# Two-layer message-passing graph network over node and edge features

A Trainium2 kernel in raw Bass, and a series of changes to it. Each change is traced through the code, then its result is given.

The kernel has one instruction stream for each of the five engines, and every order between engines comes from a counted semaphore wait. Nodes are processed in `NCH` chunks: PE transposes and projects a chunk, the scalar engine unloads it, the scalar and vector engines split the projection into BF16 parts, the vector engine adds a Gram product to `gram_n`, and SP stores the rows. Edges are processed in `G` groups of `STEPS` = 5 steps: gpsimd gathers source rows, the vector engine builds one-hot tiles over a 128-row destination window, and PE multiplies them into messages and window sums. The sums leave through `seg_sb` and an accumulating DMA into `sums0` or `sums1`. All matmul results share the eight banks of `ps`; `flat` addresses the same banks at 512 columns each.

## The inputs

The reference program's inputs, by name, type and shape:

~~~text
x: float32 [12500, 96]
src: int32 [400000]
dst: int32 [400000]
edge_attr_4: float32 [400000, 4]
edge_attr_96: float32 [400000, 96]
L0_gnn_W_node: float32 [96, 96]
L0_gnn_b_node: float32 [96]
L0_gnn_g_node: float32 [96]
L0_gnn_beta_node: float32 [96]
L0_gnn_W_edge: float32 [4, 96]
L0_gnn_b_edge: float32 [96]
L0_gnn_g_edge: float32 [96]
L0_gnn_beta_edge: float32 [96]
L0_gnn_W_msg: float32 [288, 96]
L0_gnn_b_msg: float32 [96]
L0_gnn_g_msg: float32 [96]
L0_gnn_beta_msg: float32 [96]
L1_gnn_Wm1: float32 [192, 96]
L1_gnn_bm1: float32 [96]
L1_gnn_Wm2: float32 [96, 96]
L1_gnn_bm2: float32 [96]
L1_gnn_Wu1: float32 [192, 96]
L1_gnn_bu1: float32 [96]
L1_gnn_Wu2: float32 [96, 96]
L1_gnn_bu2: float32 [96]
~~~

## The kernel

This version passes the check below. Parts that the changes do not touch are left out, as marked.

~~~python
import concourse.bass as bass
from concourse import mybir
from contextlib import ExitStack
F32 = mybir.dt.float32
BF16 = mybir.dt.bfloat16
I32 = mybir.dt.int32
ALU = mybir.AluOpType
ACT = mybir.ActivationFunctionType
AX = mybir.AxisListType
P = 128
EPS = 1e-5
def build_gnn(nc, x, src, dst, edge4, mask, W_node, b_node, g_node, beta_node, W_edge, b_edge, g_edge,
              beta_edge, W_msg, b_msg, g_msg, beta_msg, Wm1, bm1, Wm2, bm2, Wu1, bu1, Wu2, bu2, out):
    N, C = x.shape
    E, KE = edge4.shape
    STEPS, ST = 5, 5
    TG = STEPS * ST
    GE = TG * P
    G = E // GE
    NT = 100
    NP = N // NT
    CH = 5
    NCH = NT // CH
    assert G * GE == E and NP * NT == N and NP <= P and NCH % 2 == 0
    C1 = C + 1
    STC = ST * C
    CHC = CH * C
    NR = N + P
# ... lines 29 to 34 left out
    srows = [nc.dram_tensor(f"source_rows{k}", (N, C), F32, kind="Internal").ap() for k in range(2)]
    drows = [nc.dram_tensor(f"dest_rows{k}", (NR, 3 * C), BF16, kind="Internal").ap() for k in range(2)]
    sums0 = nc.dram_tensor("sums0", (NR, C1), F32, kind="Internal").ap()
    sums1 = nc.dram_tensor("sums1", (NR, C), F32, kind="Internal").ap()
    h1_dram = nc.dram_tensor("h1_rows", (N, C), F32, kind="Internal").ap()
# ... lines 40 to 43 left out
    with ctx:
        def sb(name, shape, dt=F32):
            return ctx.enter_context(nc.sbuf_tensor(name, shape, dt))
        def sem(name):
            return ctx.enter_context(nc.semaphore(name))
# ... lines 49 to 104 left out
        ps = ctx.enter_context(nc.psum_tensor("ps", [P, 8, 512], F32))
# ... lines 106 to 115 left out
        base_cast = sem("base_cast")
        rel_ready = sem("rel_ready")
        we_ready = sem("we_ready")
        xs_in = [[sem(f"xs_in{k}{b}") for b in range(2)] for k in range(2)]
# ... lines 120 to 122 left out
        uhm_ready = [sem(f"uhm_ready{k}") for k in range(2)]
        r1_ready = [sem(f"r1_ready{k}") for k in range(2)]
        mid_ready = [sem(f"mid_ready{k}") for k in range(2)]
        low_ready = [sem(f"low_ready{k}") for k in range(2)]
        u_out = [[sem(f"u_out{k}{b}") for b in range(2)] for k in range(2)]
        v_out = [[sem(f"v_out{k}{b}") for b in range(2)] for k in range(2)]
        gram_step = sem("gram_step")
        nodegram_ready = sem("nodegram_ready")
        h_copied = sem("h_copied")
        root_wanted, root_ready = sem("root_wanted"), sem("root_ready")
        diag_ready, rows_spread, rows_ready = sem("diag_ready"), sem("rows_spread"), sem("rows_ready")
        ce_ready, ce_done, wc1_ready = sem("ce_ready"), sem("ce_done"), sem("wc1_ready")
        a_ea_in, a_eaT, a_eaT_sb, a_he, a_relu, a_bn = (sem("a_" + n) for n in
            ("ea_in", "eaT", "eaT_sb", "he", "relu", "bn"))
        a_mv, a_turn = sem("a_mv"), sem("a_turn")
        class EdgeSems:
            def __init__(self, k):
                self.rows_used = sem(f"rows_used{k}")
                self.onehot_ready = sem(f"onehot_ready{k}")
                self.onehot_used = sem(f"onehot_used{k}")
                self.T_done = sem(f"T_done{k}")
                self.T_copied = sem(f"T_copied{k}")
                self.H_relu = sem(f"H_relu{k}")
                self.P_done = sem(f"P_done{k}")
                self.win_in = sem(f"win_in{k}")
                self.win_ready = sem(f"win_ready{k}")
                self.seg_out = sem(f"seg_out{k}")
                self.added = sem(f"added{k}")
                self.turn = sem(f"turn{k}")
                if k == 0:
                    self.H_done = sem(f"H_done{k}")
                    self.h_ready = sem(f"h_ready{k}")
                    self.ld_in = sem(f"ld_in{k}")
                    self.eaT_done = sem(f"eaT_done{k}")
                    self.eaT_sb = sem(f"eaT_sb{k}")
                else:
                    self.P_out = sem(f"P_out{k}")
                    self.mask_in = [sem(f"mask_in{k}{i}") for i in range(STEPS)]
                self.idx_in = [sem(f"idx_in{k}{i}") for i in range(STEPS)]
                self.gathered = [sem(f"gathered{k}{i}") for i in range(STEPS)]
        L = (EdgeSems(0), EdgeSems(1))
        L0, L1 = L
        s_in = [sem(f"s_in{b}") for b in range(2)]
        y_scaled, y_added, z_summed = sem("y_scaled"), sem("y_added"), sem("z_summed")
        ln_own = [sem("ln_" + n) for n in ("bnd", "turn", "agg", "inv")]
        g_own = [sem("g_" + n) for n in ("bnd", "turn", "agg", "inv")]
        ln_y, ln_sq, ln_root, ln_c, ln_done = (sem("ln_" + n) for n in ("y", "sq", "root", "c", "done"))
        h1_out = [sem(f"h1_out{b}") for b in range(2)]
        f_in = [sem(f"f_in{b}") for b in range(2)]
        f_T, f_mT, f_z, f_zr, f_zT, f_zT_sb, f_o = (sem("f_" + n) for n in ("T", "mT", "z", "zr", "zT", "zT_sb", "o"))
        g_y, g_sq, g_root, g_c, g_done = (sem("g_" + n) for n in ("y", "sq", "root", "c", "done"))
        o_out = [sem(f"o_out{b}") for b in range(2)]
        VAR, ROOT, INV = 30, 31, 32
        CR = 2
        N_ZERO = 2 + sum(-(-w // 512) + 1 for w in (NT * C1, NT * C))
        N_CONST = 10
        PARAMS = []
        PARAMS += [(proj_w[0][0:C, 0:C], W_msg[0:C, :]), (proj_w[0][0:C, C:2 * C], W_msg[C:2 * C, :]),
                   (proj_w[0][0:C, 2 * C:3 * C], W_node), (proj_w[0][C:C1, 2 * C:3 * C], b_node.unsqueeze(0)),
                   (proj_w[1][0:C, 0:C], Wm1[0:C, :]), (proj_w[1][0:C, C:2 * C], Wm1[C:2 * C, :]),
                   (proj_w[1][0:C, 2 * C:3 * C], Wu1[0:C, :]), (proj_w[1][C:C1, C:2 * C], bm1.unsqueeze(0)),
                   (proj_w[1][C:C1, 2 * C:3 * C], bu1.unsqueeze(0)),
                   (wc[:, :], W_msg[2 * C:3 * C, :]), (bmsg_row[C:C1, :], b_msg.unsqueeze(0)),
                   (wm2[0:C, :], Wm2), (wm2[C:C1, :], bm2.unsqueeze(0)), (wu1b[:, :], Wu1[C:2 * C, :]),
# ... lines 187 to 189 left out
        BE, GEDGE, BEDGE, GN, BN, GM, BM = range(7)
        N_PARAMS = len(PARAMS) + TG
        block = ctx.enter_context(nc.Block())
        @block.sync
        def _(sp):
# ... lines 195 to 198 left out
                    sp.dma_start(we_rep[KE * t:KE * (t + 1), :], W_edge).then_inc(param_in, 16)
                first = dst.rearrange("(g e) -> g e", e=GE)[:, 0:1].rearrange("g a -> a g")
                sp.dma_start(base_i[:, :], first).then_inc(dst_in, 16)
            def store_chunk(k, i, b):
                c = 2 * i + b
                sp.wait_ge(uhm_ready[k], c + 1)
                sp.dma_start(srows_v[k][:, bass.ds(c * CHC, CHC)], u_st[b][:, :]).then_inc(u_out[k][b], 16)
                sp.wait_ge(low_ready[k], CR + c + 1)
                sp.dma_start(drows_v[k][:, bass.ds(c * 3 * CHC, 3 * CHC)],
                             v_st[b][:, :, :, :].rearrange("p a b c -> p (a b c)")).then_inc(v_out[k][b], 16)
            for b in range(2):
                sp.dma_start(xs[b][:, :], x_v[:, b * CHC:(b + 1) * CHC]).then_inc(xs_in[0][b], 16)
            sp.dma_start(relraw.rearrange("p (g t) -> p g t", t=TG), dst_v).then_inc(dst_in, 16)
            sp.dma_start(x_all[:, :], x_v).then_inc(xall_in, 16)
            sp.wait_ge(const_ready, 1)
            sp.dma_start(proj_w[0][C:C1, 0:2 * C], zeros[0:1, 0:2 * C]).then_inc(zero_w, 16)
            sp.dma_start(proj_w[1][C:C1, 0:C], zeros[0:1, 0:C]).then_inc(zero_w, 16)
            for k in range(2):
                sp.dma_start(drows[k][N:NR, :], zeros[:, 0:3 * C // 2].bitcast(BF16)).then_inc(zero_in, 16)
            for table, width in ((sums0, C1), (sums1, C)):
                whole = NT * width
                body = table[0:N, :].rearrange("(p j) c -> p (j c)", j=NT)
                for at in range(0, whole, 512):
                    n = min(512, whole - at)
                    sp.dma_start(body[:, at:at + n], zeros[0:NP, 0:n]).then_inc(zero_in, 16)
                sp.dma_start(table[N:NR, :], zeros[:, 0:width]).then_inc(zero_in, 16)
            with sp.Fori(0, NCH // 2 - 1) as i:
                for b in range(2):
                    sp.wait_ge(xs_T[0], 2 * i + b + 1)
                    sp.dma_start(xs[b][:, :], x_v[:, bass.ds((2 * i + 2 + b) * CHC, CHC)]).then_inc(xs_in[0][b], 16)
                    store_chunk(0, i, b)
            for b in range(2):
# ... lines 231 to 235 left out
            def load_indices(s, i, j):
                sp.dma_start(idx[:, j, :], src_v[bass.ds(i, 1), :, j * ST:(j + 1) * ST].rearrange("a p t -> (a p) t"))\
                  .then_inc(s.idx_in[j], 16)
            def first_of(i):
                return sp.value_load(dst[bass.ds(i * GE, 1)].unsqueeze(0), min_val=0, max_val=N - 1)
            def load_window(s, k, first):
                sp.dma_start(win_ld[:, :], drows[k][bass.ds(first, P), :]).then_inc(s.win_in, 16)
            def load_attributes(i):
                sp.dma_start(eas[:, :], edge4_v[bass.ds(i, 1), :, :].rearrange("a p n -> (a p) n")).then_inc(L0.ld_in, 16)
            def load_factors(i, j):
                sp.dma_start(mtile[:, j, :], mask_v[bass.ds(i, 1), :, j * STC:(j + 1) * STC].rearrange("a p n -> (a p) n"))\
                  .then_inc(L1.mask_in[j], 16)
            def layer_loads(k):
                s = L[k]
                for j in range(STEPS):
                    load_indices(s, 0, j)
                    if k == 1:
                        load_factors(0, j)
                if k == 0:
                    sp.wait_ge(a_eaT, G)
                    load_attributes(0)
                first = first_of(0)
                for b in range(2):
                    sp.wait_ge(v_out[k][b], 16 * (NCH // 2))
                sp.wait_ge(zero_in, 16 * N_ZERO)
                load_window(s, k, first)
                with sp.Fori(1, G) as i:
                    first = first_of(i)
                    sp.wait_ge(s.win_ready, i)
                    load_window(s, k, first)
                    if k == 0:
                        sp.wait_ge(L0.eaT_done, i)
                        load_attributes(i)
                    for j in range(STEPS):
                        sp.wait_ge(s.rows_used, STEPS * (i - 1) + j + 1)
                        load_indices(s, i, j)
                        if k == 1:
                            sp.wait_ge(L1.P_out, STEPS * (i - 1) + j + 1)
                            load_factors(i, j)
            layer_loads(0)
            first = first_of(0)
            sp.wait_ge(L0.eaT_done, G)
            load_attributes(0)
            sp.wait_ge(L0.win_ready, G)
            load_window(L0, 0, first)
            sp.wait_ge(L0.added, 16 * G)
            s0v = sums0[0:N, :].rearrange("(p j) c -> p (j c)", j=NT)
            for b in range(2):
                sp.dma_start(s_ch[b][:, :, :].rearrange("p a b -> p (a b)"), s0v[:, b * CH * C1:(b + 1) * CH * C1]).then_inc(s_in[b], 16)
            def store_h1(i, b):
                c = 2 * i + b
                sp.wait_ge(ln_done, c + 1)
                sp.dma_start(h1_v[:, bass.ds(c * CHC, CHC)], xs[b][:, :]).then_inc(h1_out[b], 16)
            with sp.Fori(0, NCH // 2 - 1) as i:
                for b in range(2):
# ... lines 291 to 299 left out
            first = first_of(0)
            sp.wait_ge(L1.win_ready, G)
            load_window(L1, 1, first)
            sp.wait_ge(L1.added, 16 * G)
            for b in range(2):
                sp.wait_ge(h1_out[b], 16 * (NCH // 2))
            s1v = sums1[0:N, :].rearrange("(p j) c -> p (j c)", j=NT)
            def load_final(c, b):
                sp.dma_start(xs[b][:, :], s1v[:, bass.ds(c * CHC, CHC)]).then_inc(f_in[b], 16)
                sp.dma_start(y_ch[b][:, :], h1_v[:, bass.ds(c * CHC, CHC)]).then_inc(f_in[b], 16)
            def store_final(c, b):
                sp.wait_ge(g_done, c + 1)
                sp.dma_start(out_v[:, bass.ds(c * CHC, CHC)], u_st[b][:, :]).then_inc(o_out[b], 16)
# ... lines 313 to 317 left out
                    load_final(2 * i + 2 + b, b)
            for b in range(2):
                store_final(NCH - 2 + b, b)
            for b in range(2):
                sp.wait_ge(o_out[b], 16 * (NCH // 2))
                sp.wait_ge(u_out[0][b], 16 * (NCH // 2))
                sp.wait_ge(u_out[1][b], 16 * (NCH // 2))
        @block.gpsimd
        def _(pool):
            pool.memset(zeros[:, :], 0.0).then_inc(const_ready, 1)
            pool.memset(ones[:, :], 1.0).then_inc(const_ready, 1)
            pool.iota(iota_i[:, :], pattern=[[1, P]], base=0, channel_multiplier=0).then_inc(const_ready, 1)
            pool.memset(ident[:, :], 0.0).then_inc(const_ready, 1)
            pool.memset(blockmask[:, :], 1.0).then_inc(const_ready, 1)
            for b in range(2):
                pool.memset(h_st[b][:, :, C:C1], 1.0).then_inc(const_ready, 1)
            pool.memset(hm[:, :, :, C:C1], 1.0).then_inc(const_ready, 1)
            pool.memset(rel[:, G * TG:], 0.0).then_inc(const_ready, 1)
            pool.memset(ce_lhs[:, :], 0.0).then_inc(const_ready, 1)
            pool.wait_ge(const_ready, N_CONST)
            pool.affine_select(out=ident[:, :], in_=ident[:, :], compare_op=ALU.not_equal, fill=1.0, base=0,
                               pattern=[[-1, P]], channel_multiplier=1).then_inc(const_ready, 1)
            pool.affine_select(out=blockmask[:, :], in_=blockmask[:, :], compare_op=ALU.is_ge, fill=0.0, base=0,
                               pattern=[[-KE, TG]], channel_multiplier=1).then_inc(const_ready, 1)
            pool.wait_ge(const_ready, N_CONST + 2)
            pool.affine_select(out=blockmask[:, :], in_=blockmask[:, :], compare_op=ALU.is_ge, fill=0.0, base=KE - 1,
                               pattern=[[KE, TG]], channel_multiplier=-1).then_inc(const_ready, 1)
            def add_sums(k, i):
                s = L[k]
                table, width = ((sums0, C1), (sums1, C))[k]
                first = pool.value_load(dst[bass.ds(i * GE, 1)].unsqueeze(0), min_val=0, max_val=N - 1)
                pool.wait_ge(s.added, 16 * i)
                pool.wait_ge(s.seg_out, i + 1)
                pool.wait_ge(zero_in, 16 * N_ZERO)
                pool.dma_start(table[bass.ds(first, P), :], seg_sb[:, 0:width], accum_op=ALU.add).then_inc(s.added, 16)
            def gathers(k, i):
                s = L[k]
                pool.wait_ge(s.idx_in[0], 16 * i + 16)
                pool.sem_inc(s.turn, 1)
                for j in range(STEPS):
                    if j:
                        pool.wait_ge(u_out[k][1], 16 * (NCH // 2))
                        pool.wait_ge(s.idx_in[j], 16 * i + 16)
                    for t in range(ST):
                        pool.indirect_dma_start(
                            out=grows[:, j, t * C:(t + 1) * C], out_offset=None, in_=srows[k],
                            in_offset=bass.IndirectOffsetOnAxis(ap=idx[:, j, t:t + 1], axis=0)).then_inc(s.gathered[j], 16)
            for k in range(2):
                for b in range(2):
                    pool.wait_ge(u_out[k][b], 16 * (NCH // 2))
                gathers(k, 0)
                with pool.Fori(1, G) as i:
                    gathers(k, i)
                    add_sums(k, i - 1)
                add_sums(k, G - 1)
        @block.tensor
        def _(pe):
            pe.wait_ge(const_ready, N_CONST + 3)
            pe.wait_ge(base_cast, 1)
            nc.tensor.matmul(ps[:, 7, 0:G], ones[0:1, 0:P], base_f[:, :], start=True, stop=True).then_inc(base_bc, 1)
            pe.wait_ge(param_in, 16 * N_PARAMS)
            pe.wait_ge(bias_rows, 1)
            pe.wait_ge(zero_w, 32)
            def transpose_chunk(k, c, b):
                for j in range(CH):
                    last = nc.tensor.transpose(flat[0:C, j * P:j * P + NP], xs[b][:, j * C:(j + 1) * C], ident[0:NP, 0:NP])
                last.then_inc(xs_T[k], 1)
            def project_chunk(k, c, b):
                for j in range(CH):
                    for m in range(3):
                        last = nc.tensor.matmul(ps[0:NP, 2 + 3 * b + m, j * C:(j + 1) * C], xT[b][:, j * NP:(j + 1) * NP],
                                                proj_w[k][:, m * C:(m + 1) * C], start=True, stop=True)
                last.then_inc(proj_done[k], 1)
            def chunk_products(k, i, b):
                c = 2 * i + b
                if k == 0:
                    pe.wait_ge(xs_in[0][b], 16 * (i + 1))
                else:
                    pe.wait_ge(ln_done, c + 1)
                pe.wait_ge(xT_ready[k], c)
                if k == 0:
                    pe.wait_ge(gram_step, c)
                transpose_chunk(k, c, b)
                pe.wait_ge(low_ready[k], c + 1)
                pe.wait_ge(xT_ready[k], c + 1)
                project_chunk(k, c, b)
                if k == 0:
                    pe.wait_ge(uhm_ready[0], c + 1)
                    for j in range(CH):
                        last = nc.tensor.matmul(ps[0:C, 1, 2 * P:2 * P + C1], h_st[b][:, j, 0:C], h_st[b][:, j, :],
                                                start=(j == 0), stop=(j == CH - 1))
                    last.then_inc(nodegram_ready, 1)
            pe.wait_ge(rel_ready, 1)
            with pe.Fori(0, NCH // 2) as i:
                for b in range(2):
                    chunk_products(0, i, b)
            def spread_rows(n):
                for m in range(n):
                    last = nc.tensor.matmul(ps[0:NP, 7, m * C:(m + 1) * C], ones[0:C, 0:NP], diag[:, m, :], start=True, stop=True)
                return last
            pe.wait_ge(diag_ready, 1)
            spread_rows(2).then_inc(rows_spread, 1)
            def attributes_T():
                return nc.tensor.transpose(ps[0:TG * KE, 1, P:2 * P], eas[:, :], ident[:, :])
            def edge_hidden(j, bank=4):
                for t in range(ST):
                    last = nc.tensor.matmul(flat[0:C, bank * 512 + t * P:bank * 512 + (t + 1) * P], we_blk[:, j * ST + t, :], eaT[:, :],
                                            start=True, stop=True)
                return last
            pe.wait_ge(we_ready, 1)
            with pe.Fori(0, G) as i:
# ... lines 429 to 431 left out
                for j in range(STEPS):
                    if j == 0:
                        pe.wait_ge(a_relu, STEPS * i)
                    else:
                        pe.wait_ge(a_relu, STEPS * i + j - 1)
                    edge_hidden(j, 2 + 2 * (j % 2)).then_inc(a_he, 1)
            pe.wait_ge(ce_ready, 1)
            nc.tensor.matmul(ps[0:C1, 7, 0:C], ce_lhs[:, :], wc[:, :], start=True, stop=True).then_inc(ce_done, 1)
            def onehot_T(j):
                for t in range(ST):
                    last = nc.tensor.transpose(flat[:, t * P:(t + 1) * P], onehot[:, j, t * P:(t + 1) * P], ident[:, :])
                return last
            def sum_step(j, width, gram):
                for t in range(ST):
                    first, final = j == 0 and t == 0, j == STEPS - 1 and t == ST - 1
                    last = nc.tensor.matmul(ps[:, 6, 0:width], onehot[:, j, t * P:(t + 1) * P], hm[:, j, t, 0:width],
                                            start=first, stop=final)
                    if gram:
                        last = nc.tensor.matmul(ps[0:C, 7, 0:C1], hm[:, j, t, 0:C], hm[:, j, t, :], start=first, stop=final)
                return last
            s = L0
            def T0(n, j):
                pe.wait_ge(s.onehot_ready, n + 1)
                pe.wait_ge(s.T_copied, n)
                onehot_T(j).then_inc(s.T_done, 1)
            def H0(n, j):
                pe.wait_ge(s.H_relu, n)
                edge_hidden(j).then_inc(s.H_done, 1)
            def EA0(i):
                pe.wait_ge(s.ld_in, 16 * (i + 1))
                attributes_T().then_inc(s.eaT_done, 1)
            def P0(n, j):
                pe.wait_ge(s.H_relu, n + 1)
                pe.wait_ge(s.T_copied, n + 1)
                pe.wait_ge(s.rows_used, n if j == 0 else n - 1)
                for t in range(ST):
                    o = ps[:, 2 + j % 2, t * C:(t + 1) * C]
                    nc.tensor.matmul(o, heT[:, j, t * P:(t + 1) * P], wc1[:, :], start=True, stop=False)
                    for m in range(3):
                        last = nc.tensor.matmul(o, onehotT[:, j, t * P:(t + 1) * P], win[:, m * C:(m + 1) * C],
                                                start=False, stop=(m == 2))
                last.then_inc(s.P_done, 1)
            def S0(n, j):
                pe.wait_ge(s.h_ready, n + 1)
                sum_step(j, C1, True).then_inc(s.onehot_used, 1)
            pe.sem_inc(s.onehot_used, STEPS)
            pe.wait_ge(wc1_ready, 1)
            EA0(0)
            pe.wait_ge(s.eaT_sb, 1)
            T0(0, 0)
            H0(0, 0)
            with pe.Fori(0, G) as i:
                for j in range(STEPS):
                    n = STEPS * i + j
                    if j == 0:
                        pe.wait_ge(s.win_ready, i + 1)
                    P0(n, j)
                    if j == 1:
                        pe.wait_ge(s.seg_out, i)
                    if j:
                        S0(n - 1, j - 1)
                    if j == STEPS - 1:
                        pe.wait_ge(s.eaT_sb, i + 2)
                    T0(n + 1, (j + 1) % STEPS)
                    H0(n + 1, (j + 1) % STEPS)
                    if j == STEPS - 2:
                        pe.wait_ge(s.T_copied, n + 2)
                        EA0(i + 1)
                S0(STEPS * i + STEPS - 1, STEPS - 1)
# ... lines 501 to 506 left out
            def T1(n, j):
                pe.wait_ge(s.onehot_ready, n + 1)
                pe.wait_ge(s.T_copied, n)
                onehot_T(j).then_inc(s.T_done, 1)
            def X1(n, i, j):
                pe.wait_ge(s.T_copied, n + 1)
                pe.wait_ge(s.H_relu, n if j == 0 else n - 1)
                pe.wait_ge(s.gathered[j], 16 * ST * (i + 1))
                at = (2 + 2 * (j % 2)) * 512
                for t in range(ST):
                    o = flat[0:C, at + t * P:at + (t + 1) * P]
                    for m in range(3):
                        nc.tensor.matmul(o, win[:, m * C:(m + 1) * C], onehotT[:, j, t * P:(t + 1) * P],
                                         start=(m == 0), stop=False)
                    last = nc.tensor.matmul(o, grows[:, j, t * C:(t + 1) * C], ident[:, :], start=False, stop=True)
                last.then_inc(s.rows_used, 1)
            def E1(n, j):
                pe.wait_ge(s.H_relu, n + 1)
                pe.wait_ge(s.P_out, n)
                for t in range(ST):
                    last = nc.tensor.matmul(ps[:, 7, t * C:(t + 1) * C], heT[:, j, t * P:(t + 1) * P], wm2[:, :], start=True, stop=True)
                last.then_inc(s.P_done, 1)
            def S1(n, j):
                pe.wait_ge(s.P_out, n + 1)
                sum_step(j, C, False).then_inc(s.onehot_used, 1)
            pe.sem_inc(s.onehot_used, STEPS)
            T1(0, 0)
            with pe.Fori(0, G) as i:
                for j in range(STEPS):
                    n = STEPS * i + j
                    if j == 0:
                        pe.wait_ge(s.win_ready, i + 1)
                    X1(n, i, j)
                    if j:
                        E1(n - 1, j - 1)
                    if j == 2:
                        pe.wait_ge(s.seg_out, i)
                    if j > 1:
                        S1(n - 2, j - 2)
# ... lines 546 to 549 left out
                S1(n, STEPS - 1)
            pe.wait_ge(L1.T_copied, STEPS * G + 1)
            def final_chunk(i, b):
                c = 2 * i + b
# ... lines 554 to 577 left out
        def _(act):
# ... lines 579 to 581 left out
            def copy_T(k, c, b):
                act.wait_ge(xs_T[k], c + 1)
                nc.scalar.copy(xT[b][0:C, :].rearrange("p (j n) -> p j n", j=CH),
                               flat[0:C, 0:CH * P].rearrange("p (j n) -> p j n", j=CH)[:, :, 0:NP]).then_inc(xT_ready[k], 1)
            def unload_chunk(k, i, b):
# ... lines 587 to 601 left out
                nc.scalar.copy(v_st[b][:, :, 1, :], v_r1[b][:, :].rearrange("p (a b) -> p a b", b=C)).then_inc(mid_ready[k], 1)
            act.wait_ge(const_ready, N_CONST + 3)
            with act.Fori(0, NCH // 2) as i:
                for b in range(2):
                    unload_chunk(0, i, b)
            def coefficient_root(n):
                act.wait_ge(root_wanted, n + 1)
                nc.scalar.activation(stat[:, ROOT:ROOT + 1], stat[:, VAR:VAR + 1], ACT.Sqrt).then_inc(root_ready, 1)
            coefficient_root(0)
            def attributes_copy(done, arrived, i):
                act.wait_ge(arrived, i + 1)
                nc.scalar.copy(eaT[:, :], ps[0:TG * KE, 1, P:2 * P]).then_inc(done, 1)
            def hidden_relu(j, bank=4):
                return nc.scalar.activation(heT[0:C, j, :], flat[0:C, bank * 512:bank * 512 + ST * P], ACT.Relu,
                                            bias=cols[:, BE:BE + 1])
# ... lines 617 to 624 left out
            def copy_onehot_T(s, n, j):
                act.wait_ge(s.T_done, n + 1)
                nc.scalar.copy(onehotT[:, j, :], flat[:, 0:ST * P]).then_inc(s.T_copied, 1)
            s = L0
            def HE(n, j):
                act.wait_ge(s.H_done, n + 1)
                hidden_relu(j).then_inc(s.H_relu, 1)
            attributes_copy(s.eaT_sb, s.eaT_done, 0)
            copy_onehot_T(s, 0, 0)
            HE(0, 0)
            with act.Fori(0, G) as i:
                for j in range(STEPS):
                    n = STEPS * i + j
                    act.wait_ge(s.rows_used, n + 1)
                    nc.scalar.activation(hm[:, j, :, 0:C], pre[:, j, :].rearrange("p (a b) -> p a b", b=C), ACT.Relu)\
                      .then_inc(s.h_ready, 1)
                    copy_onehot_T(s, n + 1, (j + 1) % STEPS)
                    HE(n + 1, (j + 1) % STEPS)
# ... lines 643 to 645 left out
            def norm(i, b, x_t, y_t, sq, root, cc, done):
                c = 2 * i + b
                act.wait_ge(sq, c + 1)
                nc.scalar.activation(ln_rs[b][:, :], ln_mv[b][:, :, 1], ACT.Sqrt).then_inc(root, 1)
                act.wait_ge(cc, c + 1)
                for j in range(CH):
                    last = nc.scalar.activation(x_t[b][:, j * C:(j + 1) * C], y_t[b][:, j * C:(j + 1) * C], ACT.Identity,
                                                bias=ln_nb[b][:, j:j + 1], scale=ln_rs[b][:, j:j + 1])
                last.then_inc(done, 1)
# ... lines 655 to 662 left out
            with act.Fori(0, G) as i:
                for j in range(STEPS):
                    n = STEPS * i + j
                    act.wait_ge(s.rows_used, n + 1)
                    at = (2 + 2 * (j % 2)) * 512
                    nc.scalar.activation(heT[0:C, j, :], flat[0:C, at:at + ST * P], ACT.Relu).then_inc(s.H_relu, 1)
                    copy_onehot_T(s, n + 1, (j + 1) % STEPS)
            with act.Fori(0, NCH // 2) as i:
# ... lines 671 to 681 left out
        def _(dve):
            chain = [0]
            def link(ins):
                chain[0] += 1
                ins.then_inc(link_v, 1)
                dve.wait_ge(link_v, chain[0])
# ... lines 688 to 690 left out
            for b in range(2):
                nc.vector.memset(xT[b][C:C1, :], 1.0)
            nc.vector.memset(heT[C:C1, :, :], 1.0).then_inc(bias_rows, 1)
            def col(i):
                return stat[:, i:i + 1]
            dve.wait_ge(const_ready, N_CONST + 3)
            nc.vector.tensor_copy(iota[:, :], iota_i[:, :])
            dve.wait_ge(base_cast, 2)
            dve.wait_ge(base_bc, 1)
            r3 = rel[:, 0:G * TG].rearrange("p (g t) -> p g t", t=TG)
            nc.vector.tensor_tensor(r3, r3, ps[:, 7, 0:G].unsqueeze(2).to_broadcast([P, G, TG]), ALU.subtract)\
              .then_inc(rel_ready, 1)
            dve.wait_ge(param_in, 16 * N_PARAMS)
            nc.vector.tensor_tensor(we_blk[:, :, :], we_rep[:, :].unsqueeze(1).to_broadcast([TG * KE, TG, C]),
# ... lines 705 to 707 left out
            def split_chunk(k, c, b):
                dve.wait_ge(uhm_ready[k], c + 1)
                vp = ps[0:NP, 3 + 3 * b, 0:CHC].rearrange("p (a b) -> p a b", b=C)
                r1 = v_r1[b][:, :].rearrange("p (a b) -> p a b", b=C)
                nc.vector.tensor_tensor(r1, vp, v_st[b][:, :, 0, :], ALU.subtract).then_inc(r1_ready[k], 1)
            def split_low(k, c, b):
                r1 = v_r1[b][:, :].rearrange("p (a b) -> p a b", b=C)
                dve.wait_ge(mid_ready[k], c + 1)
                nc.vector.tensor_tensor(v_st[b][:, :, 2, :], r1, v_st[b][:, :, 1, :], ALU.subtract).then_inc(low_ready[k], 1)
            with dve.Fori(0, NCH // 2) as i:
                for b in range(2):
# ... lines 719 to 723 left out
                    dve.wait_ge(nodegram_ready, c + 1)
                    nc.vector.tensor_tensor(gram_n[:, :], gram_n[:, :], ps[0:C, 1, 2 * P:2 * P + C1], ALU.add).then_inc(gram_step, 1)
            roots = [0]
            def coefficients(mean, a, c, gamma, beta):
                nc.vector.tensor_scalar(col(VAR), col(VAR), 0.0, EPS, ALU.max, ALU.add).then_inc(root_wanted, 1)
                roots[0] += 1
                dve.wait_ge(root_ready, roots[0])
                link(nc.vector.reciprocal(col(INV), col(ROOT)))
                link(nc.vector.tensor_tensor(col(a), col(INV), cols[:, gamma:gamma + 1], ALU.mult))
                link(nc.vector.tensor_tensor(col(INV), col(a), col(mean), ALU.mult))
                link(nc.vector.tensor_tensor(col(c), cols[:, beta:beta + 1], col(INV), ALU.subtract))
            def gram_coefficients(gram, count, mean, a, c, gamma, beta):
                link(nc.vector.tensor_tensor(diag[:, 0, :], gram[:, 0:C], ident[0:C, 0:C], ALU.mult))
                link(nc.vector.reduce_sum(col(VAR), diag[:, 0, :], AX.X))
                link(nc.vector.tensor_scalar(col(VAR), col(VAR), 1.0 / count, None, ALU.mult))
                link(nc.vector.tensor_scalar(col(mean), gram[:, C:C1], 1.0 / count, None, ALU.mult))
                link(nc.vector.tensor_tensor(col(INV), col(mean), col(mean), ALU.mult))
                link(nc.vector.tensor_tensor(col(VAR), col(VAR), col(INV), ALU.subtract))
                coefficients(mean, a, c, gamma, beta)
            def spread(a, c, nth):
                link(nc.vector.tensor_scalar(diag[:, 0, :], ident[0:C, 0:C], col(a), None, ALU.mult))
                nc.vector.tensor_scalar(diag[:, 1, :], ident[0:C, 0:C], col(c), None, ALU.mult).then_inc(diag_ready, 1)
                dve.wait_ge(rows_spread, nth)
                link(nc.vector.tensor_copy(rows[:, :, :].rearrange("p a b -> p (a b)"), ps[0:NP, 7, 0:2 * C]))
            dve.wait_ge(gram_step, NCH)
            gram_coefficients(gram_n, N, 0, 1, 2, GN, BN)
            spread(1, 2, 1)
# ... lines 751 to 753 left out
            def row(m, n):
                return rows[:, m, :].unsqueeze(1).to_broadcast([NP, n, C])
# ... lines 756 to 758 left out
            with dve.Fori(0, G) as i:
                for j in range(STEPS):
                    dve.wait_ge(a_relu, STEPS * i + j + 1)
                    half = ST * P // 2
                    nc.vector.bn_stats(bn_edge[:, 2 * j, :], heT[0:C, j, 0:half])
                    nc.vector.bn_stats(bn_edge[:, 2 * j + 1, :], heT[0:C, j, half:2 * half]).then_inc(a_bn, 1)
                dve.wait_ge(a_bn, STEPS * (i + 2))
                dve.sem_inc(a_turn, 1)
# ... lines 767 to 784 left out
            def make_onehot(s, n, j):
                dve.wait_ge(s.onehot_used, n + 1)
                nc.vector.tensor_tensor(onehot[:, j, :].rearrange("p (t w) -> p t w", w=P),
                                        iota[:, :].unsqueeze(1).to_broadcast([P, ST, P]),
                                        rel[:, bass.ds(n * ST, ST)].unsqueeze(2).to_broadcast([P, ST, P]),
                                        ALU.is_equal).then_inc(s.onehot_ready, 1)
            def copy_window(s, i):
                dve.wait_ge(s.win_in, 16 * (i + 1))
                nc.vector.tensor_copy(win[:, :], win_ld[:, :]).then_inc(s.win_ready, 1)
            def norm_stats(c, b, own, sq):
                bnd, turn, agg, _ = own
                for j in range(CH):
                    last = nc.vector.bn_stats(ln_bn[b][:, j, :], y_ch[b][:, j * C:(j + 1) * C])
                last.then_inc(bnd, 1)
                dve.wait_ge(bnd, c + 1)
                dve.sem_inc(turn, 1)
                for j in range(CH):
                    last = nc.vector.bn_aggr(ln_mv[b][:, j, :], ln_bn[b][:, j, :])
                last.then_inc(agg, 1)
                dve.wait_ge(agg, c + 1)
                nc.vector.tensor_scalar(ln_mv[b][:, :, 1], ln_mv[b][:, :, 1], EPS, None, ALU.add).then_inc(sq, 1)
            def norm_scale(c, b, own, root, ready):
                dve.wait_ge(root, c + 1)
                nc.vector.reciprocal(ln_rs[b][:, :], ln_rs[b][:, :]).then_inc(own[3], 1)
                dve.wait_ge(own[3], c + 1)
                nc.vector.scalar_tensor_tensor(ln_nb[b][:, :], ln_mv[b][:, :, 0], -1.0, ln_rs[b][:, :], ALU.mult, ALU.mult)\
                  .then_inc(ready, 1)
# ... lines 812 to 847 left out
            for k in range(2):
# ... lines 849 to 852 left out
                with dve.Fori(0, G) as i:
                    for j in range(STEPS):
                        n = STEPS * i + j
                        make_onehot(s, n + 2, (j + 2) % STEPS)
                        dve.wait_ge(s.P_done, n + 1)
                        if k == 0:
                            dve.wait_ge(s.gathered[j], 16 * ST * (i + 1))
                            nc.vector.tensor_tensor(pre[:, j, :], ps[:, 2 + j % 2, 0:STC], grows[:, j, :], ALU.add)\
                              .then_inc(s.rows_used, 1)
                        else:
                            dve.wait_ge(s.mask_in[j], 16 * (i + 1))
                            nc.vector.tensor_tensor(hm[:, j, :, 0:C], ps[:, 7, 0:STC].rearrange("p (a b) -> p a b", b=C),
                                                    mtile[:, j, :].rearrange("p (a b) -> p a b", b=C), ALU.mult)\
                              .then_inc(s.P_out, 1)
                    copy_window(s, i + 1)
                    dve.wait_ge(s.onehot_used, STEPS * (i + 2))
                    dve.wait_ge(s.added, 16 * i)
                    if k == 0:
                        nc.vector.tensor_copy(seg_sb[:, :], ps[:, 6, 0:C1])
                        nc.vector.tensor_tensor(gram_m[:, :], gram_m[:, :], ps[0:C, 7, 0:C1], ALU.add).then_inc(s.seg_out, 1)
                    else:
                        nc.vector.tensor_copy(seg_sb[:, 0:C], ps[:, 6, 0:C]).then_inc(s.seg_out, 1)
                if k == 0:
                    dve.wait_ge(s.seg_out, G)
                    gram_coefficients(gram_m, E, 7, 8, 9, GM, BM)
                    spread(8, 9, 2)
# ... lines 879 to 881 left out
_INS = ["x", "src", "dst", "edge_attr_4", "edge_attr_96", "L0_gnn_W_node", "L0_gnn_b_node", "L0_gnn_g_node",
# ... lines 883 to 885 left out
def kernel(**inputs):
# ... lines 887 to 891 left out
    for name in _INS:
        a = np.ascontiguousarray(inputs[name])
        arrays[f"in_{name}"] = a
        args.append(nc.dram_tensor(f"in_{name}", a.shape, mybir.dt.from_np(a.dtype), kind="ExternalInput").ap())
    out = nc.dram_tensor("out_nodes", inputs["x"].shape, F32, kind="ExternalOutput").ap()
# ... lines 897 to 900 left out
~~~

## The check

Each version is built for the chip and then run in the instruction-level simulator with its race detector on. The run must end, and the outputs must be finite and agree with the reference within bounds. A version can fail by a data race (a PSUM bank conflict among them), a semaphore race, a deadlock, NaN or inf, wrong values, a read of memory that it has not written, or a refusal by the build. The simulator fills memory that was never written with NaN and refuses most reads of bytes that still belong to an earlier tile.

## Change 1, to the kernel above

~~~diff
--- before.py
+++ after.py
@@ -1,6 +1,7 @@
 import concourse.bass as bass
 from concourse import mybir
 from contextlib import ExitStack
+from types import SimpleNamespace
 F32 = mybir.dt.float32
 BF16 = mybir.dt.bfloat16
 I32 = mybir.dt.int32
@@ -135,32 +136,15 @@
         a_ea_in, a_eaT, a_eaT_sb, a_he, a_relu, a_bn = (sem("a_" + n) for n in
             ("ea_in", "eaT", "eaT_sb", "he", "relu", "bn"))
         a_mv, a_turn = sem("a_mv"), sem("a_turn")
-        class EdgeSems:
-            def __init__(self, k):
-                self.rows_used = sem(f"rows_used{k}")
-                self.onehot_ready = sem(f"onehot_ready{k}")
-                self.onehot_used = sem(f"onehot_used{k}")
-                self.T_done = sem(f"T_done{k}")
-                self.T_copied = sem(f"T_copied{k}")
-                self.H_relu = sem(f"H_relu{k}")
-                self.P_done = sem(f"P_done{k}")
-                self.win_in = sem(f"win_in{k}")
-                self.win_ready = sem(f"win_ready{k}")
-                self.seg_out = sem(f"seg_out{k}")
-                self.added = sem(f"added{k}")
-                self.turn = sem(f"turn{k}")
-                if k == 0:
-                    self.H_done = sem(f"H_done{k}")
-                    self.h_ready = sem(f"h_ready{k}")
-                    self.ld_in = sem(f"ld_in{k}")
-                    self.eaT_done = sem(f"eaT_done{k}")
-                    self.eaT_sb = sem(f"eaT_sb{k}")
-                else:
-                    self.P_out = sem(f"P_out{k}")
-                    self.mask_in = [sem(f"mask_in{k}{i}") for i in range(STEPS)]
-                self.idx_in = [sem(f"idx_in{k}{i}") for i in range(STEPS)]
-                self.gathered = [sem(f"gathered{k}{i}") for i in range(STEPS)]
-        L = (EdgeSems(0), EdgeSems(1))
+        L = []
+        for k in range(2):
+            names = ["rows_used", "onehot_ready", "onehot_used", "T_done", "T_copied", "H_relu", "P_done", "win_in",
+                     "win_ready", "seg_out", "added", "turn"]
+            names += ["H_done", "h_ready", "ld_in", "eaT_done", "eaT_sb"] if k == 0 else ["P_out"]
+            rings = ["idx_in", "gathered"] + ["mask_in"] * k
+            s = SimpleNamespace(**{n: sem(f"{n}{k}") for n in names},
+                                **{n: [sem(f"{n}{k}{i}") for i in range(STEPS)] for n in rings})
+            L.append(s)
         L0, L1 = L
         s_in = [sem(f"s_in{b}") for b in range(2)]
         y_scaled, y_added, z_summed = sem("y_scaled"), sem("y_added"), sem("z_summed")
@@ -403,11 +387,11 @@
                 project_chunk(k, c, b)
                 if k == 0:
                     pe.wait_ge(uhm_ready[0], c + 1)
+                    pe.wait_ge(gram_step, c)
                     for j in range(CH):
                         last = nc.tensor.matmul(ps[0:C, 1, 2 * P:2 * P + C1], h_st[b][:, j, 0:C], h_st[b][:, j, :],
                                                 start=(j == 0), stop=(j == CH - 1))
                     last.then_inc(nodegram_ready, 1)
-            pe.wait_ge(rel_ready, 1)
             with pe.Fori(0, NCH // 2) as i:
                 for b in range(2):
                     chunk_products(0, i, b)
~~~

The change builds the per-layer semaphores as `SimpleNamespace` objects, adds a `gram_step` wait before the node Gram matmuls and removes PE's `rel_ready` wait. Two things are to be checked: whether `project_chunk` writes bank 7 of `ps` only after the vector engine has read `ps[:, 7, 0:G]` for `rel`, and whether each namespace holds every semaphore that its layer's code names.

`project_chunk` writes `ps[0:NP, 2 + 3 * b + m, ...]` with m from 0 to 2. Chunk 0 writes banks 2, 3 and 4, so `project_chunk` first writes bank 7 in chunk 1, at b = 1 and m = 2. The vector engine reads `ps[:, 7, 0:G]` in its subtraction into `r3`; its additions into `gram_n`, each stepping `gram_step` by one, come later in its stream. Chunk 1 opens with `pe.wait_ge(gram_step, c)` at c = 1, which needs chunk 0's addition complete. The Trainium skill's PSUM page calls the vector engine's queue strict FIFO, so the bank 7 read has ended by then. The added wait repeats a threshold already met, so it blocks nothing.

Both layers get the twelve names of the removed class. Layer 0 adds `H_done`, `h_ready`, `ld_in`, `eaT_done` and `eaT_sb`; layer 1 adds `P_out`. `["mask_in"] * k` is empty at k = 0 and one ring at k = 1. That gives 12 + 5 + 10 = 27 and 12 + 1 + 15 = 28 semaphores, the class's own members, and `L0, L1 = L` unpacks them in order.

Verdict: it passes the check.

Result: the version passed the check.

## Change 2, on top of change 1

~~~diff
--- before.py
+++ after.py
@@ -387,7 +387,6 @@
                 project_chunk(k, c, b)
                 if k == 0:
                     pe.wait_ge(uhm_ready[0], c + 1)
-                    pe.wait_ge(gram_step, c)
                     for j in range(CH):
                         last = nc.tensor.matmul(ps[0:C, 1, 2 * P:2 * P + C1], h_st[b][:, j, 0:C], h_st[b][:, j, :],
                                                 start=(j == 0), stop=(j == CH - 1))
@@ -461,8 +460,8 @@
             pe.sem_inc(s.onehot_used, STEPS)
             pe.wait_ge(wc1_ready, 1)
             EA0(0)
+            T0(0, 0)
             pe.wait_ge(s.eaT_sb, 1)
-            T0(0, 0)
             H0(0, 0)
             with pe.Fori(0, G) as i:
                 for j in range(STEPS):
~~~

The change drops the `gram_step` wait in front of the node Gram matmuls and issues `T0(0, 0)` before the wait on `eaT_sb`. Two things are to be checked: whether each Gram product in bank 1 is read into `gram_n` before the next overwrites it, and whether `T0(0, 0)` keeps clear of `attributes_copy`'s read of bank 1.

The addition into `gram_n` reads `ps[0:C, 1, 2 * P:2 * P + C1]` and steps `gram_step` once per chunk. `chunk_products` still opens chunk c with `pe.wait_ge(gram_step, c)`, ahead of `transpose_chunk`. Products 0 to c − 1 are therefore added before PE writes anything for chunk c, and the dropped wait only repeated that threshold. The Gram products are safe.

`EA0(0)` transposes into `ps[0:TG * KE, 1, P:2 * P]` and steps `eaT_done`. That releases `attributes_copy`, which reads the same range on the scalar engine and steps `eaT_sb` when done. PE meanwhile enters `T0(0, 0)`, which waits for `onehot_ready` at 1, stepped by the vector engine, and `T_copied` at 0, true from the start. `onehot_T` then writes `flat[:, t * P:(t + 1) * P]`; t = 4 covers columns 512 to 639, which is bank 1, on all 128 partitions. `pe.wait_ge(s.eaT_sb, 1)` comes only afterwards.

The columns differ, but the Trainium skill's PSUM page forbids two engines in one bank and quadrant at once, even on disjoint columns. PE's write and the scalar read of bank 1 are unordered: a data race.

Verdict: it fails with a data race.

Result: the version failed with a data race.

~~~text
PsumBankConflict: PSUM bank conflict (core 0): PE WRITE(ps) and the earlier Activation READ(ps) both use PSUM bank 1, partitions 0-31, and nothing orders them: the earlier instruction is Activation instruction #855 and engine PE is only synchronized with Activation instructions through #854. Two engines may not access one 2048-byte PSUM bank within the same 32-partition quadrant at the same time, reads included and whether or not their bytes overlap (here partitions 0-99 on Activation and 0-127 on PE): the bank is one single-ported RAM per partition and the hardware does not arbitrate. On trn2 the NEFF runs to completion and NRT reports TRAINIUM_NC_ERROR_TYPE_PSUM_COLLISION (NRT_EXEC_COMPLETED_WITH_ERR, code 1004), a colliding read can return corrupted data and a colliding Activation or DVE write is mostly dropped; measured for every pairing of a PE write, an Activation read or write and a DVE read or write in one block, clean across quadrants and across banks. Order the two with a semaphore wait, or put them on different banks. (neuron-cc's scheduler fences such pairs, in a pass concourse does not run; Tile serializes the accesses to each PSUM bank.)
[cut]
~~~

## Change 3, on top of change 1

~~~diff
--- before.py
+++ after.py
@@ -332,7 +332,7 @@
                 first = pool.value_load(dst[bass.ds(i * GE, 1)].unsqueeze(0), min_val=0, max_val=N - 1)
                 pool.wait_ge(s.added, 16 * i)
                 pool.wait_ge(s.seg_out, i + 1)
-                pool.wait_ge(zero_in, 16 * N_ZERO)
+                pool.wait_ge(zero_in, 16)
                 pool.dma_start(table[bass.ds(first, P), :], seg_sb[:, 0:width], accum_op=ALU.add).then_inc(s.added, 16)
             def gathers(k, i):
                 s = L[k]
@@ -361,7 +361,7 @@
             nc.tensor.matmul(ps[:, 7, 0:G], ones[0:1, 0:P], base_f[:, :], start=True, stop=True).then_inc(base_bc, 1)
             pe.wait_ge(param_in, 16 * N_PARAMS)
             pe.wait_ge(bias_rows, 1)
-            pe.wait_ge(zero_w, 32)
+            pe.wait_ge(zero_in, 16 * 4)
             def transpose_chunk(k, c, b):
                 for j in range(CH):
                     last = nc.tensor.transpose(flat[0:C, j * P:j * P + NP], xs[b][:, j * C:(j + 1) * C], ident[0:NP, 0:NP])
@@ -379,8 +379,6 @@
                 else:
                     pe.wait_ge(ln_done, c + 1)
                 pe.wait_ge(xT_ready[k], c)
-                if k == 0:
-                    pe.wait_ge(gram_step, c)
                 transpose_chunk(k, c, b)
                 pe.wait_ge(low_ready[k], c + 1)
                 pe.wait_ge(xT_ready[k], c + 1)
@@ -392,6 +390,7 @@
                         last = nc.tensor.matmul(ps[0:C, 1, 2 * P:2 * P + C1], h_st[b][:, j, 0:C], h_st[b][:, j, :],
                                                 start=(j == 0), stop=(j == CH - 1))
                     last.then_inc(nodegram_ready, 1)
+            pe.wait_ge(rel_ready, 1)
             with pe.Fori(0, NCH // 2) as i:
                 for b in range(2):
                     chunk_products(0, i, b)
~~~

The change lowers `add_sums`' `zero_in` threshold, makes PE wait on `zero_in` instead of `zero_w`, drops the `gram_step` wait before `transpose_chunk` and restores the `rel_ready` wait. Two things are to be checked: whether `transpose_chunk` stays apart from the vector engine's Gram read in bank 1, and whether the zeros that PE and `add_sums` rely on, in `proj_w` and the sums tables, have landed.

`transpose_chunk` writes `flat[0:C, j * P:j * P + NP]`, and j = 4 starts at column 512, in bank 1. The vector engine's addition into `gram_n` reads bank 1 on the same partitions. Before chunk c's transposes PE now waits for `xs_in[0][b]`, stepped by DMA, and `xT_ready[0]` at c, stepped by the scalar copies. The remaining `gram_step` wait stands behind the transposes, so from chunk 1 on they can meet the read of product c − 1. This is one fault.

The zero rows of `proj_w` count on `zero_w`, while PE now waits for `zero_in` at 64. `zero_in` is stepped 16 by each of `N_ZERO` stores into `drows` and the sums tables; `N_ZERO` is 4 plus every 512-column piece. SP issues them with no wait between. The Trainium skill's DMA page says such completions are not FIFO, so 64 may be filled by early or late stores. The wait identifies no particular stores and covers none of `proj_w`: a semaphore race. `add_sums` at 16 stays covered: it first waits for `seg_out`, which needs `win_ready`, and SP loads every window after its own wait for `zero_in` at `16 * N_ZERO`. PE's wait has no such cover, since it precedes the chunk loop and all edge work.

Verdict: it fails with a semaphore race.

Result: the version failed with a semaphore race.

~~~text
SemaphoreRace: PE (I-1125) waits for semaphore $104 zero_in >= 64, which can be met by SP (I-108) (incremented it to 16), SP (I-109) (incremented it to 32), SP (I-110) (incremented it to 48), SP (I-111) (incremented it to 64) and also by SP (I-146) (incremented it to 624), SP (I-147) (incremented it to 640), SP (I-148) (incremented it to 656), SP (I-149) (incremented it to 672): on hardware the wait may pass after either.
~~~

## Change 4, on top of change 1

~~~diff
--- before.py
+++ after.py
@@ -387,11 +387,11 @@
                 project_chunk(k, c, b)
                 if k == 0:
                     pe.wait_ge(uhm_ready[0], c + 1)
-                    pe.wait_ge(gram_step, c)
                     for j in range(CH):
                         last = nc.tensor.matmul(ps[0:C, 1, 2 * P:2 * P + C1], h_st[b][:, j, 0:C], h_st[b][:, j, :],
                                                 start=(j == 0), stop=(j == CH - 1))
                     last.then_inc(nodegram_ready, 1)
+            pe.wait_ge(rel_ready, 1)
             with pe.Fori(0, NCH // 2) as i:
                 for b in range(2):
                     chunk_products(0, i, b)
~~~

The change removes the `gram_step` wait directly before the node Gram matmuls and makes PE wait on `rel_ready` before the first chunk loop. Two things are to be checked: whether `rel_ready` is reached without needing anything that PE issues after that wait, and whether the `gram_step` wait before `transpose_chunk` keeps each Gram product in bank 1 until it has been added to `gram_n`.

`rel_ready` is stepped by the vector engine's subtraction into `r3`, behind waits for `const_ready` at 13, `base_cast` at 2 and `base_bc` at 1. The first is Pool's nine memsets, its `iota` and three `affine_select` steps. The data to cast, `base_i` and `relraw`, are loaded by SP ahead of its waits on `xs_T[0]`. `base_bc` is stepped by PE's own matmul into `ps[:, 7, 0:G]`, which stands above the new wait. The subtraction therefore needs no chunk work, and the kernel above, which has the same wait at the same place, runs to its end: PE's wait can be met.

Gram product c lies in `ps[0:C, 1, 2 * P:2 * P + C1]`. The vector engine reads it after `nodegram_ready` reaches c + 1 and then steps `gram_step` to c + 1. PE's next write to bank 1 is the j = 4 transpose of chunk c + 1, at column 512 of `flat`, and `pe.wait_ge(gram_step, c)` precedes it with threshold c + 1. `copy_T` of chunk c has left bank 1 before the product starts, because PE waits for `xT_ready[k]` at c + 1. After the last chunk PE waits for `diag_ready`, which follows `dve.wait_ge(gram_step, NCH)`. Every product is added before bank 1 changes.

Verdict: it passes the check.

Result: the version passed the check.
